# A change to a kernel

A Trainium2 kernel in raw Bass. Each change is traced through the code before it is run; then its result is given, and at the end why.

## The inputs

From the reference program:

~~~python
kernel_name = 'mk_gnn_ffn_d1_gnn_r8_4cca5f'
~~~

The reference program's inputs, by name, type and shape:

~~~text
x: float32 [6250, 256]
src: int32 [100000]
dst: int32 [100000]
edge_weight: float32 [100000]
L0_gnn_weight: float32 [32, 256]
L0_gnn_gamma: float32 [256]
L0_gnn_beta: float32 [256]
L0_ffn_W_gat: float32 [256, 16]
L0_ffn_att_src: float32 [4, 4]
L0_ffn_att_dst: float32 [4, 4]
L0_ffn_b_gat: float32 [16]
L0_ffn_ln_gamma: float32 [16]
L0_ffn_ln_beta: float32 [16]
L0_ffn_W1: float32 [4, 256, 512]
L0_ffn_b1: float32 [4, 512]
L0_ffn_W2: float32 [4, 512, 256]
L0_ffn_b2: float32 [4, 256]
L0_ffn_edge_index: int32 [2, 131072]
~~~

## The kernel

This version passes the check below. Parts that the changes do not touch are left out, as marked.

~~~python
import concourse.bass as bass
import concourse.mybir as mybir
from contextlib import ExitStack, contextmanager
P = 128
IDX = [[0, 1, 2, 3, 4, 5, 6, 7], [1, 0, 3, 2, 5, 4, 7, 6], [2, 3, 0, 1, 6, 7, 4, 5], [3, 2, 1, 0, 7, 6, 5, 4],
       [4, 5, 6, 7, 0, 1, 2, 3], [5, 4, 7, 6, 1, 0, 3, 2], [6, 7, 4, 5, 2, 3, 0, 1], [7, 6, 5, 4, 3, 2, 1, 0]]
SIGN = [[1, 1, 1, 1, 1, 1, 1, 1], [1, -1, 1, -1, 1, -1, -1, 1], [1, -1, -1, 1, 1, 1, -1, -1],
        [1, 1, -1, -1, 1, -1, 1, -1], [1, -1, -1, -1, -1, 1, 1, 1], [1, 1, -1, 1, -1, -1, -1, 1],
        [1, 1, 1, -1, -1, 1, -1, -1], [1, -1, 1, 1, -1, -1, 1, -1]]
BIG = 1e30
EPS = 1e-5
class Chain:
    def __init__(self, eng, sem):
        self.eng, self.sem, self.base, self.n, self.turn = eng, sem, 0, 0, None
    def value(self):
        return self.base + self.n if self.turn is None else self.turn + (self.base + self.n)
    def __call__(self, ins):
        self.mark(ins)
        self.wait()
    def mark(self, ins):
        ins.then_inc(self.sem, 1)
        self.n += 1
    def wait(self):
        self.eng.wait_ge(self.sem, self.value())
    @contextmanager
    def loop(self, first, end, per):
        self.base, self.n = self.base + self.n - first * per, 0
        with self.eng.Fori(first, end) as i:
            self.turn = i * per
            yield i
            assert self.n == per, (self.n, per)
        self.base, self.n, self.turn = self.base + end * per, 0, None
def gnn_moe(nc, x, src, dst, edge_weight, gnn_w, gnn_gamma, gnn_beta, w_gat, att_src, att_dst, b_gat,
            ln_gamma, ln_beta, w1, b1, w2, b2, edge_index, out):
    f32, bf16, i32, u32 = mybir.dt.float32, mybir.dt.bfloat16, mybir.dt.int32, mybir.dt.uint32
    ALU, ACT, AX = mybir.AluOpType, mybir.ActivationFunctionType, mybir.AxisListType
    N, D = x.shape
    NT = -(-N // P)
    NP = NT * P
    LAST = N - (NT - 1) * P
    E1 = src.shape[0]
    FULL = E1 // P
    REST = E1 - FULL * P
    ROWB = -(-(FULL + 1 + NT + 1) // P)
    STEPS = FULL + 1 + NT
    HS = 13
    TURNS = 32
    assert TURNS * 2 * HS >= STEPS and (TURNS + 1) * 2 * HS <= ROWB * P
    E2 = edge_index.shape[1]
    RUN = E2 // P
    GT = 4
    HT = 16
    RT = RUN // (2 * HT)
    assert RT == TURNS and RUN % (2 * HT) == 0
    CH = 2 * HT
    NE, FF = w1.shape[0], w1.shape[2]
    H = w_gat.shape[1] // NE
    HE = H * NE
    KD = D // P
    MF = FF // P
    TB = 2 * P
    FT = NP // TB
    assert FT * TB + P == NP and FT < TURNS and FT % 2 == 0
    LOADS = 7
    LN = NT // LOADS
    CT = 3
    LAG = 3
    N0 = CT + 2
    N1 = N0 + (NT - 1) // 2
    W = HE + 2 * H
    LF = H + HE
    SINK = E2
    def dram(name, shape, dt=f32):
        return nc.dram_tensor(name, shape, dt).ap()
# ... lines 75 to 85 left out
    with ctx:
        def sb(name, shape, dt=f32):
            return ctx.enter_context(nc.sbuf_tensor(name, shape, dt))
        def sem(name):
            return ctx.enter_context(nc.semaphore(name))
# ... lines 91 to 95 left out
        x3T = acc
        regC = sb("regC", [P, 2 * HS * (D + P)])
        rows = regC[:, 0:2 * HS * D].rearrange("p (a s d) -> p a s d", a=2, s=HS)
        onehot = regC[:, 2 * HS * D:2 * HS * (D + P)].rearrange("p (a s d) -> p a s d", a=2, s=HS)
        w1s = regC[:, 0:NE * KD * FF].rearrange("p (e k f) -> p e k f", e=NE, k=KD)
        w2s = regC[:, NE * KD * FF:NE * KD * FF + NE * MF * D].rearrange("p (e k f) -> p e k f", e=NE, k=MF)
# ... lines 102 to 104 left out
        EX = NE * (KD * FF + MF * D)
        EXB = EX + NE * D
        oltb = regC[:, EXB:EXB + GT * P].bitcast(bf16).rearrange("p (a b c) -> p a b c", a=2, b=GT)
        assert EXB + GT * P <= 2 * HS * (D + P)
        b2s = regC[0:1, EX:EX + NE * D].rearrange("p (e d) -> p e d", e=NE)
        RD = 3 * ROWB * P
# ... lines 111 to 113 left out
        before = regB[:, 3 * RD:3 * RD + ROWB * ROWB * P // 2].bitcast(bf16).rearrange("p (c k) -> p c k", c=ROWB)
# ... lines 115 to 123 left out
        regE = sb("regE", [P, 4 * ROWB * P + 16])
        stcol = regE[:, 0:RD].rearrange("p (q k) -> p q k", q=3)
        step_src = regE[:, RD:RD + ROWB * P].bitcast(u32)
        xin = regE[:, 0:2 * D].rearrange("p (a d) -> p a d", a=2)
# ... lines 128 to 155 left out
        iot = sb("iot", [P, P], i32)
        iof = sb("iof", [P, P])
        iob = sb("iob", [P, P], bf16)
        pidx = sb("pidx", [P, ROWB], i32)
# ... lines 160 to 165 left out
        ZC = 148
        ZR = (E2 + NP) * H // P // ZC
# ... lines 168 to 177 left out
        CB = -(-NP // 512)
# ... lines 179 to 188 left out
        jki = sb("jki", [P, ROWB], i32)
        wins = sb("wins", [1, 2 * TURNS, 16], i32)
        idxr = sb("idxr", [P, 2, 16], u32)
        cnt = sb("cnt", [P, NT])
# ... lines 193 to 241 left out
        YB = NT * D // ((NE + 1) * D)
        YR = YB + 2 * HS * (D + P) // ((NE + 1) * D)
        def ring(b):
            reg, k = (regB, b) if b < YB else (regC, b - YB)
            return reg[:, k * (NE + 1) * D:(k + 1) * (NE + 1) * D].rearrange("p (e d) -> p e d", e=NE + 1)
        bank = [ctx.enter_context(nc.psum_tensor(f"bank{i}", [P, 512], f32)) for i in range(8)]
        def slot(s):
            return bank[s % 7][:, 0:D]
        SB = HS - 7
        s_fill = sem("s_fill")
# ... lines 252 to 260 left out
        s_v = sem("s_v")
        s_idx, s_oh, s_hist, s_sel, s_step, s_acc = [sem(n) for n in ("s_idx", "s_oh", "s_hist", "s_sel", "s_step", "s_acc")]
        s_row = [sem("s_row0"), sem("s_row1")]
        s_zero, s_adz = sem("s_zero"), sem("s_adz")
        s_cnt, s_pre, s_t0 = sem("s_cnt"), sem("s_pre"), sem("s_t0")
        s_icol, s_lastk, s_lastd = sem("s_icol"), sem("s_lastk"), sem("s_lastd")
        s_bo, s_bn, s_bc, s_sdb, s_bnr, s_tanh = [sem(n) for n in ("s_bo", "s_bn", "s_bc", "s_sdb", "s_bnr", "s_tanh")]
        s_ol, s_r, s_t, s_trp, s_olt, s_eq, s_u, s_g, s_gm, s_pos = [
            sem(n) for n in ("s_ol", "s_r", "s_t", "s_trp", "s_olt", "s_eq", "s_u", "s_g", "s_gm", "s_pos")]
        s_scat = [sem("s_scat0"), sem("s_scat1")]
        s_xin = [sem("s_xin0"), sem("s_xin1")]
        s_x2d = [sem("s_x2d0"), sem("s_x2d1")]
        s_px, s_mvn, s_sdn, s_rsn, s_x2, s_x3, s_x3t, s_x3c, s_tabp, s_tab = [
            sem(n) for n in ("s_px", "s_mvn", "s_sdn", "s_rsn", "s_x2", "s_x3", "s_x3t", "s_x3c", "s_tabp", "s_tab")]
        s_wexp, s_noded, s_seidx, s_ads, s_srt, s_keys, s_k0, s_arow, s_adr = [
            sem(n) for n in ("s_wexp", "s_noded", "s_seidx", "s_ads", "s_srt", "s_keys", "s_k0", "s_arow", "s_adr")]
        s_gidx = sem("s_gidx")
        s_grow = [sem("s_grow0"), sem("s_grow1")]
        s_sc, s_ww, s_lc = sem("s_sc"), sem("s_ww"), sem("s_lc")
        s_lcd = [sem("s_lcd0"), sem("s_lcd1")]
        s_up, s_hh, s_dn, s_yo = sem("s_up"), sem("s_hh"), sem("s_dn"), sem("s_yo")
        s_yd = [sem("s_yd0"), sem("s_yd1")]
        s_cin, s_ctr, s_ce, s_cx, s_cb, s_cbt, s_fidx, s_frow, s_fe, s_fx, s_fst, s_fixed, s_esum = [
            sem(n) for n in ("s_cin", "s_ctr", "s_ce", "s_cx", "s_cb", "s_cbt", "s_fidx", "s_frow", "s_fe", "s_fx",
                             "s_fst", "s_fixed", "s_esum")]
        s_tt, s_begun, s_begun_v = [sem(n) for n in ("s_tt", "s_begun", "s_begun_v")]
        s_ma, s_mx, s_sqv, s_sqa = sem("s_ma"), sem("s_mx"), sem("s_sqv"), sem("s_sqa")
        s_yl = [sem(f"s_yl{i}") for i in range(YR)]
        s_cmb = sem("s_cmb")
        s_out = [sem(f"s_out{i}") for i in range(YR)]
        def each(ap, n):
            return ap.unsqueeze(2).to_broadcast([ap.shape[0], ap.shape[1], n])
        def every(ap, n):
            return ap.unsqueeze(1).to_broadcast([ap.shape[0], n, ap.shape[1]])
        block = ctx.enter_context(nc.Block())
        @block.sync
        def _(sp):
            sp.sem_inc(s_hist, 2)
            sp.sem_inc(s_hh, MF)
            sp.sem_inc(s_yo, 2)
            sp.sem_inc(s_acc, SB)
            sp.sem_inc(s_g, 3)
            sp.sem_inc(s_t, 1)
            sp.sem_inc(s_u, 1)
            sp.sem_inc(s_gm, 1)
            sp.sem_inc(s_px, 2)
            sp.sem_inc(s_x3, 1)
            sp.sem_inc(s_bc, 1)
            for s in s_x2d + s_lcd + s_yd:
                sp.sem_inc(s, 16)
            sp.wait_ge(s_fill, 1)
            with nc.allow_non_contiguous_dma(reason="short parameter vectors"):
                for q, a in ((0, src), (1, dst)):
                    fb = (ROWB - 1) * P
                    sp.dma_start(eint[:, 0:ROWB - 1, q, :], a[0:fb * P].rearrange("(c p e) -> p c e", p=P, e=P)).then_inc(s_edge, 16)
                    sp.dma_start(eint[0:FULL - fb, ROWB - 1, q, :], a[fb * P:FULL * P].rearrange("(p e) -> p e", e=P)).then_inc(s_edge, 16)
                    sp.dma_start(eint[FULL - fb:FULL - fb + 1, ROWB - 1, q, 0:REST], a[FULL * P:E1].rearrange("(a e) -> a e", a=1)).then_inc(s_edge, 16)
                sp.dma_start(erow[:, 0:ROWB - 1, 2, :], edge_weight[0:fb * P].rearrange("(c p e) -> p c e", p=P, e=P)).then_inc(s_edge, 16)
                sp.dma_start(erow[0:FULL - fb, ROWB - 1, 2, :], edge_weight[fb * P:FULL * P].rearrange("(p e) -> p e", e=P)).then_inc(s_edge, 16)
                sp.dma_start(erow[FULL - fb:FULL - fb + 1, ROWB - 1, 2, 0:REST], edge_weight[FULL * P:E1].rearrange("(a e) -> a e", a=1)).then_inc(s_edge, 16)
                for c in range(LOADS):
                    n0, n1 = c * LN, min((c + 1) * LN, NT - 1)
                    sp.dma_start(xa[:, n0:n1, :], x[n0 * P:n1 * P, :].rearrange("(n p) d -> p n d", p=P)).then_inc(s_x[c], 16)
                sp.dma_start(xa[0:LAST, NT - 1, :], x[(NT - 1) * P:N, :]).then_inc(s_x[LOADS - 1], 16)
                sp.dma_start(kint[:, :], edge_index[1, :].rearrange("(p t) -> p t", p=P)).then_inc(s_gat, 16)
                sp.dma_start(sint[:, :], edge_index[0, :].rearrange("(p t) -> p t", p=P)).then_inc(s_gat, 16)
                for g in range(4):
                    sp.dma_start(ham4[32 * g:32 * g + 32, :], gnn_w[:, :]).then_inc(s_par, 16)
                sp.dma_start(gam[:, :], gnn_gamma.rearrange("(m p) -> p m", p=P)).then_inc(s_par, 16)
                sp.dma_start(bet[:, :], gnn_beta.rearrange("(m p) -> p m", p=P)).then_inc(s_par, 16)
                sp.dma_start(wg[:, :, 0:HE], w_gat.rearrange("(k p) f -> p k f", p=P)).then_inc(s_par, 16)
                for q, a in ((0, att_src), (1, att_dst)):
                    sp.dma_start(attb[:, q, :], a.rearrange("h e -> (h e)").partition_broadcast(P)).then_inc(s_par, 16)
                for q, a in ((0, b_gat), (1, ln_gamma), (2, ln_beta)):
                    sp.dma_start(gatp[:, q, :], a.partition_broadcast(P)).then_inc(s_par, 16)
                for e in range(NE):
                    sp.dma_start(b1s[:, e, :], b1[e, :].rearrange("(m p) -> p m", p=P)).then_inc(s_par, 16)
            sp.wait_ge(s_rows, 1)
            sp.dma_start(rows_d.rearrange("(c p) w -> p c w", p=P), erow[:, :, :, :].rearrange("p c q e -> p c (q e)")).then_inc(s_rowsd, 16)
            for c in range(LOADS):
                sp.wait_ge(s_x1, c + 1)
                sp.dma_start(x1_d[c * LN * P:(c + 1) * LN * P, :].rearrange("(n p) d -> p n d", p=P),
                             xa[:, c * LN:(c + 1) * LN, :]).then_inc(s_x1d, 16)
            sp.wait_ge(s_win, 1)
            with nc.allow_non_contiguous_dma(reason="896 window numbers"):
                sp.dma_start(win_d.rearrange("(c p) -> p c", p=P), jki[:, :]).then_inc(s_wind, 16)
            sp.wait_ge(s_wind, 16)
            sp.dma_start(wins[:, :, 0:HS], win_d[0:2 * TURNS * HS].rearrange("(o a s) -> o a s", o=1, s=HS)).then_inc(s_wind, 16)
            sp.wait_ge(s_zero, 2)
            sp.dma_start(adst_d.rearrange("(p q t) h -> p q (t h)", p=P, q=ZR), every(zero[:, :], ZR)).then_inc(s_adz, 16)
            sp.dma_start(sorted_d.rearrange("(p q t) w -> p q (t w)", p=P, q=HT), every(zero[:, 0:P], HT)).then_inc(s_adz, 16)
            sp.dma_start(sums_d[SINK:SINK + 1, :], sinkrow[:, :]).then_inc(s_adz, 16)
            sp.wait_ge(s_step, 2 * HS * TURNS)
            for e in range(NE):
                sp.dma_start(w1s[:, e, :, :], w1[e].rearrange("(k p) f -> p k f", p=P)).then_inc(s_wexp, 16)
                sp.dma_start(w2s[:, e, :, :], w2[e].rearrange("(k p) f -> p k f", p=P)).then_inc(s_wexp, 16)
            sp.dma_start(b2s, b2.rearrange("(a e) d -> a e d", a=1)).then_inc(s_wexp, 16)
            def load_x(n, hf, rows_n=P):
                sp.wait_ge(s_px, n + 1)
                sp.dma_start(xin[0:rows_n, hf, :], x[bass.ds(n * P, rows_n), :]).then_inc(s_xin[hf], 16)
            def store_x2(n, hf):
                sp.wait_ge(s_x2, n + 1)
                sp.dma_start(x2_d[bass.ds(n * P, P), :], x2o[:, hf, :]).then_inc(s_x2d[hf], 16)
            with sp.Fori(0, (NT - 1) // 2) as i:
                load_x(i * 2, 0)
                load_x(i * 2 + 1, 1)
                store_x2(i * 2, 0)
                store_x2(i * 2 + 1, 1)
            load_x(NT - 1, 0, LAST)
            store_x2(NT - 1, 0)
            sp.wait_ge(s_tab, NT)
            sp.dma_start(node_d.rearrange("(n p) w -> p n w", p=P), tab[:, :, :]).then_inc(s_noded, 16)
            for hf in range(2):
                sp.wait_ge(s_scat[hf], 16 * HT * RT)
            sp.dma_start(pay[:, 0:RUN, :], sorted_d.rearrange("(p t) w -> p t w", p=P)).then_inc(s_srt, 16)
            with nc.allow_non_contiguous_dma(reason="one key of each partition"):
                sp.wait_ge(s_lastk, 1)
                sp.dma_start(lastkey_d, lastk[:, :]).then_inc(s_lastd, 16)
                sp.wait_ge(s_lastd, 16)
                sp.dma_start(keyp[1:P, :], lastkey_d[0:P - 1, :]).then_inc(s_lastd, 16)
            sp.wait_ge(s_ads, 16 * NT)
            sp.dma_start(adraw, adst_d[0:E2, :].rearrange("(p t) h -> p t h", p=P)).then_inc(s_adr, 16)
            def store_sums(t, hf):
                sp.wait_ge(s_lc, t + 1)
                sp.dma_start(sums_d[0:E2, :].rearrange("(p t) w -> p t w", p=P)[:, bass.ds(t * CH, CH), :],
                             lc[:, hf, :, :]).then_inc(s_lcd[hf], 16)
            def store_y(t):
                for a in range(2):
                    sp.wait_ge(s_yo, t * (2 * NE) + (2 * NE + 1 + a))
                    sp.dma_start(y_d[bass.ds(t * TB + a * P, P), :, :], yo[:, a, :, :]).then_inc(s_yd[a], 16)
            AHEAD = LAG + 1
            for t in range(AHEAD):
                store_y(t)
                if t >= LAG:
                    store_sums(t - LAG, (t - LAG) % 2)
            with sp.Fori(AHEAD // 2, FT // 2) as i:
                for hf in range(2):
                    store_y(i * 2 + hf)
                    store_sums(i * 2 + (hf - LAG), (hf - LAG) % 2)
            sp.wait_ge(s_yo, (2 * FT + 1) * NE + 2)
            sp.dma_start(y_d[FT * TB:FT * TB + P, :, :], yo[:, 0, :, :]).then_inc(s_yd[0], 16)
            for t in range(FT - LAG, TURNS):
                store_sums(t, t % 2)
            sp.wait_ge(s_yd[0], 16 * (FT + 2))
            sp.wait_ge(s_yd[1], 16 * (FT + 1))
            sp.wait_ge(s_x2d[0], 16 * (NT // 2 + 2))
            sp.wait_ge(s_x2d[1], 16 * (NT // 2 + 1))
            def store_out(k):
                m = P if k < NT - 1 else LAST
                sp.wait_ge(s_cmb, k + 1)
                sp.dma_start(out[k * P:k * P + m, :], ring(k % YR)[0:m, NE, :]).then_inc(s_out[k % YR], 16)
            LEAD = 4
            stored = 0
            for n in range(NT):
                b, m = n % YR, (P if n < NT - 1 else LAST)
                if n >= YR:
                    while stored < n - YR + LEAD:
                        store_out(stored)
                        stored += 1
                    sp.wait_ge(s_out[b], 16 * (n // YR))
                sp.dma_start(ring(b)[0:m, 0:NE, :], y_d[n * P:n * P + m, :, :]).then_inc(s_yl[b], 16)
                sp.dma_start(ring(b)[0:m, NE, :], x2_d[n * P:n * P + m, :]).then_inc(s_yl[b], 16)
            for k in range(stored, NT):
                store_out(k)
            for b in range(YR):
                sp.wait_ge(s_out[b], 16 * len(range(b, NT, YR)))
        @block.gpsimd
        def _(pool):
            pool.iota(iot[:, :], pattern=[[1, P]], base=0, channel_multiplier=0)
            pool.iota(iokb[:, :], pattern=[[1, ROWB * P]], base=0, channel_multiplier=0)
            pool.iota(pidx[:, :], pattern=[[P, ROWB]], base=0, channel_multiplier=1)
            pool.memset(ident[:, :], 0.0)
            pool.memset(above[:, :], 1.0)
            pool.memset(ones[:, :], 1.0).then_inc(s_cst, 1)
            pool.wait_ge(s_cst, 1)
            pool.affine_select(out=ident[:, :], in_=ident[:, :], compare_op=ALU.not_equal, fill=1.0, base=0,
                               pattern=[[-1, P]], channel_multiplier=1)
            pool.affine_select(out=above[:, :], in_=above[:, :], compare_op=ALU.is_gt, fill=0.0, base=0,
                               pattern=[[1, P]], channel_multiplier=-1).then_inc(s_cst, 1)
            pool.wait_ge(s_iku, 1)
            pool.wait_ge(s_rowsd, 16)
            for c in range(ROWB):
                pool.indirect_dma_start(strow[:, c, :, :].rearrange("p q e -> p (q e)"), None, rows_d,
                                        bass.IndirectOffsetOnAxis(ap=iku[:, c:c + 1], axis=0)).then_inc(s_strow, 16)
            pool.wait_ge(s_x1d, 16 * LOADS)
            with pool.Fori(0, TURNS) as i:
                for hf in range(2):
                    pool.wait_ge(s_idx, i * 2 + (hf + 1))
                    pool.sem_inc(s_begun, 1)
                    for s in range(HS):
                        pool.indirect_dma_start(rows[:, hf, s, :], None, x1_d,
                                                bass.IndirectOffsetOnAxis(ap=idxr[:, hf, s:s + 1], axis=0)
# ... lines 453 to 485 left out
            for s in s_lcd:
                pool.wait_ge(s, 16 * (TURNS // 2 + 1))
            pool.indirect_dma_start(frow[:, :], None, sums_d, bass.IndirectOffsetOnAxis(ap=fidx[:, :], axis=0)).then_inc(s_frow, 16)
            pool.wait_ge(s_fst, 1)
# ... lines 490 to 495 left out
        def _(act):
# ... lines 497 to 507 left out
            def olt_copy(g, par, tp):
                act.wait_ge(s_trp, g + 1)
                act.wait_ge(s_g, g + 2)
                one = bank[par][:, :].bitcast(bf16)[:, 0:GT * P]
                act.activation(oltb[:, par, :, :].rearrange("p a b -> p (a b)"), one, ACT.Copy)
                act.activation(olt[:, par, :, :].rearrange("p a b -> p (a b)"), one, ACT.Copy).then_inc(s_olt, 1)
            def rank(G, gi):
                act.wait_ge(s_r, G + 1)
                act.wait_ge(s_g, G + 1)
                act.activation(run4[:, gi, :, :].rearrange("p a b -> p (a b)"), bank[3][:, 0:GT * NT], ACT.Copy).then_inc(s_t, 1)
                olt_copy(G + 1, (gi + 1) % 2, None)
            def next_tanh(n):
                act.activation(tt[:, :, :], gnn[:, :, bass.ds(n * P, P)], ACT.Copy).then_inc(s_tt, 1)
            def node(n, hf, gi, turn, ahead=True):
                if gi == 0 and not (isinstance(n, int) and n == 0):
                    act.wait_ge(s_tabp, n)
                    act.activation(tab[:, bass.ds(n - 1, 1), :].rearrange("p a w -> p (a w)"), bank[7][:, 0:W], ACT.Copy).then_inc(s_tab, 1)
                if gi == 1:
                    act.wait_ge(s_mvn, n + 1)
# ... lines 527 to 531 left out
                if gi == 3:
                    act.wait_ge(s_x3t, n + 1)
                    act.activation(xt[:, :, :], bank[6][:, 0:D].rearrange("p (k n) -> p k n", k=KD), ACT.Copy)
                    act.activation(x3T[:, :, bass.ds(n * P, P)], bank[6][:, 0:D].rearrange("p (k n) -> p k n", k=KD),
                                   ACT.Copy).then_inc(s_x3c, 1)
            def gnn_block(b, w=512):
                act.wait_ge(s_bo, b + 1)
                for m in range(KD):
                    ins = act.activation(gnn[:, m, bass.ds(b * 512, w)], bank[5 + m][:, 0:w], ACT.Copy)
                ins.then_inc(s_bc, 1)
            def turn(i, extra):
# ... lines 543 to 564 left out
            NG = HT // GT
# ... lines 566 to 579 left out
            def gelu(i, e, m, T):
                act.wait_ge(s_up, i * (NE * MF) + (e * MF + m + 1))
                act.activation(hh[:, m, 0:T], bank[m][:, 0:T], ACT.Gelu, bias=b1s[:, e, m:m + 1], scale=1.0).then_inc(s_hh, 1)
            def outputs(i, e, halves=2):
                for a in range(halves):
                    act.wait_ge(s_dn, i * (2 * NE) + (halves * e + a + 1))
                    if e == 0:
                        act.wait_ge(s_yd[a], (i + 1) * 16)
                    act.activation(yo[:, a, e, :], bank[4 + a][:, 0:D], ACT.Copy).then_inc(s_yo, 1)
            def experts(i, halves=2):
                T = halves * P
# ... lines 591 to 602 left out
            def exponentials(i):
                act.wait_ge(s_sc, i + 1)
                act.activation(rr[:, :, :], sc2[:, :, :], ACT.Exp)
                act.activation(ww[:, :, :], sc[:, :, :], ACT.Exp).then_inc(s_ww, 1)
# ... lines 607 to 612 left out
            outputs(FT, NE - 1, 1)
            with act.Fori(FT - LAG, TURNS) as i:
                exponentials(i)
            act.wait_ge(s_ce, 1)
# ... lines 617 to 628 left out
        def _(dve):
            v = Chain(dve, s_v)
            fb = ROWB - 1
            dve.memset(xa[:, NT - 1, :], 0.0)
            dve.memset(eint[:, fb, 0, :], 0)
            dve.memset(eint[:, fb, 1, :], N - 1)
            dve.memset(erow[:, fb, 2, :], 0.0).then_inc(s_fill, 1)
            dve.memset(zero[:, :], 0.0).then_inc(s_zero, 1)
            dve.memset(eps[:, :], EPS)
            dve.memset(onesb[:, :], 1.0).then_inc(s_cstv, 1)
            dve.memset(lo[:, RUN:RUN + HT], 0.0)
            dve.memset(hi[:, RUN:RUN + HT], 0.0)
            dve.memset(keyp[0:1, :], -1.0)
            dve.memset(pay[:, RUN:RUN + CH, :], 0.0)
            dve.memset(sinkrow[:, H:W], 0.0)
            dve.memset(sinkrow[:, 0:H], -BIG).then_inc(s_zero, 1)
            dve.wait_ge(s_cst, 2)
            dve.tensor_copy(iof[:, :], iot[:, :])
            dve.tensor_copy(iob[:, :], iot[:, :])
            dve.tensor_copy(pidf[:, :], pidx[:, :])
            v(dve.tensor_copy(identb[:, :], ident[:, :]))
            dve.wait_ge(s_edge, 16 * 9)
            v.mark(dve.tensor_scalar(erow[:, :, 0, :], eint[:, :, 0, :], float(N - 1), 0.0, ALU.min, ALU.max))
            dve.tensor_copy(erow[:, :, 1, :], eint[:, :, 1, :]).then_inc(s_rows, 1)
            v(dve.tensor_single_scalar(lwin[:, :], eint[:, :, 1, P - 1], 7, ALU.arith_shift_right))
            v(dve.tensor_scalar(lv[:, :], lwin[:, :], 0.0, float(NT - 1), ALU.max, ALU.min))
            v(dve.scalar_tensor_tensor(lv[:, :], lv[:, :], 1.0, pidf[:, :], ALU.add, ALU.add))
            for c in range(ROWB):
                ins = dve.tensor_scalar(before[:, c, :], iokb[:, :], lv[:, c:c + 1], None, ALU.is_ge)
            ins.then_inc(s_bef, 1)
            def stats(c):
                dve.wait_ge(s_x[c], 16 if c < LOADS - 1 else 32)
                for n in range(c * LN, (c + 1) * LN):
                    ins = dve.bn_stats(st1[:, n, :], xa[:, n, :])
                v(ins)
                for n in range(c * LN, (c + 1) * LN):
                    ins = dve.bn_aggr(mv1[:, n, :], st1[:, n, :])
                ins.then_inc(s_mv1, 1)
            def norms(c):
                part = slice(c * LN, (c + 1) * LN)
                dve.wait_ge(s_sd1, c + 1)
                v(dve.reciprocal(rs1[:, part], sd1[:, part]))
                dve.scalar_tensor_tensor(nb1[:, part], mv1[:, part, 0], -1.0, rs1[:, part], ALU.mult, ALU.mult).then_inc(s_rs1, 1)
            WALK = 3
            for c in range(WALK):
                stats(c)
                if c:
                    norms(c - 1)
            dve.wait_ge(s_ik, 1)
            v(dve.tensor_copy(ikf[:, :], bank[0][:, 0:ROWB]))
            dve.tensor_copy(iku[:, :], ikf[:, :]).then_inc(s_iku, 1)
            v(dve.tensor_tensor(jkf[:, :], pidf[:, :], ikf[:, :], ALU.subtract))
            v(dve.tensor_scalar(jkf[:, :], jkf[:, :], float(NT - 1), float(P), ALU.min, ALU.mult))
            dve.tensor_copy(jki[:, :], jkf[:, :]).then_inc(s_win, 1)
            for c in range(WALK, LOADS):
                stats(c)
                norms(c - 1)
            norms(LOADS - 1)
            dve.wait_ge(s_strow, 16 * ROWB)
            for c in range(ROWB):
                ins = dve.tensor_scalar(strow[:, c, 1, :], strow[:, c, 1, :], jkf[:, c:c + 1], None, ALU.subtract)
            ins.then_inc(s_dl, 1)
            for q in range(3):
                dve.wait_ge(s_tr, q + 1)
                v.mark(dve.tensor_copy(stcol[:, q, 0:4 * P], bank[1 + 2 * q][:, :]))
                v.mark(dve.tensor_copy(stcol[:, q, 4 * P:ROWB * P], bank[2 + 2 * q][:, 0:(ROWB - 4) * P]))
            v.wait()
            v(dve.tensor_copy(step_src, stcol[:, 0, :]))
            dve.wait_ge(s_gat, 32)
            v.mark(dve.tensor_scalar(pay[:, 0:RUN, 1], sint[:, :], float(N - 1), 0.0, ALU.min, ALU.max))
            v(dve.tensor_scalar(pay[:, 0:RUN, 0], kint[:, :], 0.0, 2.0**33, ALU.is_lt, ALU.mult))
            v(dve.tensor_tensor(pay[:, 0:RUN, 0], pay[:, 0:RUN, 0], kint[:, :], ALU.add))
            v(dve.tensor_scalar(pay[:, 0:RUN, 0], pay[:, 0:RUN, 0], float(N), None, ALU.min))
            v(dve.tensor_copy(kint[:, :], pay[:, 0:RUN, 0]))
            v(dve.tensor_single_scalar(sint[:, :], kint[:, :], P - 1, ALU.bitwise_and))
            v(dve.tensor_copy(lo[:, 0:RUN], sint[:, :]))
            v(dve.tensor_single_scalar(sint[:, :], kint[:, :], 7, ALU.arith_shift_right))
            v(dve.tensor_copy(hi[:, 0:RUN], sint[:, :]))
            dve.wait_ge(s_par, 16 * 16)
            dve.memset(grow[:, :, :, :].rearrange("p a b c -> p (a b c)")[:, KD * D:], 0.0)
            S8 = D // 8
            for q in range(8):
                r = slice(32 * (q % 4), 32 * (q % 4) + 32)
                for p in range(8):
                    j = IDX[p][q]
                    dve.tensor_scalar(ham[r, q // 4, p * S8:(p + 1) * S8], ham4[r, j * S8:(j + 1) * S8],
                                      float(SIGN[p][q]), None, ALU.mult)
            for k in range(KD):
                for q in range(2):
                    v(dve.tensor_tensor(wt[:, :], wg[:, k, 0:HE], attb[:, q, :], ALU.mult))
                    v(dve.tensor_reduce(wg[:, k, HE + q * H:HE + (q + 1) * H], wt[:, :].rearrange("p (h e) -> p h e", h=H),
                                        AX.X, ALU.add))
            v(dve.memset(regB[:, :], 0.0))
            for hf in range(2):
                dve.tensor_copy(idxr[:, hf, 0:HS], step_src[:, hf * HS:(hf + 1) * HS]).then_inc(s_idx, 1)
            regs = [dve.alloc_register(f"win{s}") for s in range(HS)]
            dve.wait_ge(s_wind, 32)
            with dve.Fori(0, TURNS) as i:
                for hf in range(2):
                    dve.wait_ge(s_hist, i * 2 + (hf + 1))
                    at = i * CH + hf * HT
                    dve.tensor_tensor(ol[:, hf, :, :], every(iob[:, :], HT), each(lo[:, bass.ds(at, HT)], P), ALU.is_equal)
                    dve.tensor_tensor(oh[:, hf, :, :], every(iob[:, 0:NT], HT), each(hi[:, bass.ds(at, HT)], NT),
                                      ALU.is_equal).then_inc(s_oh, 1)
                    for s in range(HS):
                        k = i * (2 * HS) + (hf * HS + s)
                        ins = dve.tensor_scalar(onehot[:, hf, s, :], iof[:, :], stcol[:, 1, bass.ds(k, 1)],
                                                stcol[:, 2, bass.ds(k, 1)], ALU.is_equal, ALU.mult)
                    ins.then_inc(s_sel, 1)
                for hf in range(2):
                    dve.load(regs, wins[0:1, bass.ds(i * 2 + hf, 1), 0:HS])
                    for s in range(HS):
                        k = i * (2 * HS) + (hf * HS + s)
                        w = dve.snap(regs[s], min_val=0, max_val=(NT - 1) * P)
                        dve.wait_ge(s_step, k + 1)
                        dve.wait_ge(s_acc, k + SB)
                        dve.tensor_tensor(acc[:, :, bass.ds(w, P)], acc[:, :, bass.ds(w, P)],
                                          slot(s).rearrange("p (k n) -> p k n", k=KD), ALU.add).then_inc(s_acc, 1)
                    dve.tensor_copy(idxr[:, hf, 0:HS], step_src[:, bass.ds((i + 1) * (2 * HS) + hf * HS, HS)]).then_inc(s_idx, 1)
            dve.wait_ge(s_hist, 2 * TURNS + 2)
            v(dve.tensor_copy(cnt[:, :], bank[7][:, 0:NT]))
            dve.tensor_tensor(vcol[:, :], cnt[:, NT - 1:NT], above[:, LAST:LAST + 1], ALU.mult).then_inc(s_cnt, 1)
            dve.memset(totx[:, 0:1], 0.0)
            dve.wait_ge(s_pre, 1)
            v.mark(dve.tensor_copy(cnt[:, NT - 1:NT], vcol[:, :]))
            v.mark(dve.tensor_copy(runp[:, 1:2], bank[6][:, 128:129]))
            v(dve.tensor_copy(tots[:, :], bank[6][:, 64:64 + NT]))
            v(dve.tensor_tensor_scan(totx[:, 1:NT + 1], ones[:, 0:NT], tots[:, :], 0.0, ALU.mult, ALU.add))
            v(dve.tensor_tensor(basef[:, :], bank[6][:, 0:NT], totx[:, 0:NT], ALU.add))
            dve.tensor_copy(run4[:, GT - 1, GT - 1, :], basef[:, :]).then_inc(s_t0, 1)
            v(dve.tensor_tensor(runp[:, 1:2], runp[:, 1:2], totx[:, NT - 1:NT], ALU.add))
            v(dve.tensor_scalar(runp[:, 1:2], runp[:, 1:2], float(P - 1), 1.0 / P, ALU.add, ALU.mult))
            v(dve.tensor_scalar(runi[:, :], runp[:, 1:2], 0.5 / P - 0.5, 1.0, ALU.add, ALU.max))
            v(dve.tensor_copy(runp[:, 0:1], runi[:, :]))
            v.mark(dve.tensor_scalar(runp[:, 3:4], runp[:, 0:1], -1.0, float(RUN), ALU.mult, ALU.add))
            v(dve.reciprocal(runp[:, 1:2], runp[:, 0:1]))
            v(dve.tensor_scalar(runp[:, 2:3], runp[:, 1:2], 0.5, -0.5, ALU.mult, ALU.add))
            def partition_of(out, pos):
                return dve.tensor_scalar(out, pos, runp[:, 1:2], runp[:, 2:3], ALU.mult, ALU.add)
            def place(out, pos, part):
                return dve.scalar_tensor_tensor(out, part, runp[:, 3:4], pos, ALU.mult, ALU.add)
            def onehots(G, hf, gi):
                g0 = gi * GT
                dve.tensor_tensor(ol[:, hf, g0:g0 + GT, :], every(iob[:, :], GT), each(lo[:, bass.ds(G * GT, GT)], P), ALU.is_equal)
                dve.tensor_tensor(oh[:, hf, g0:g0 + GT, :], every(iob[:, 0:NT], GT), each(hi[:, bass.ds(G * GT, GT)], NT),
                                  ALU.is_equal).then_inc(s_ol, 1)
            for g in range(HT // GT - 1):
                onehots(g, 0, g)
            def gnn_stats(b, w=512):
                dve.wait_ge(s_bc, b + 2)
                for m in range(KD):
                    ins = dve.bn_stats(stb[:, m, bass.ds(b, 1), :].rearrange("p a s -> p (a s)"), gnn[:, m, bass.ds(b * 512, w)])
                ins.then_inc(s_bn, 1)
            NG = HT // GT
            def products(G, hf, gi):
                g0 = gi * GT
                dve.wait_ge(s_g, G + 3)
                dve.tensor_tensor(gm[:, :, :], bank[4][:, 0:GT * NT].rearrange("p (a b) -> p a b", a=GT),
                                  oh[:, hf, g0:g0 + GT, :], ALU.mult).then_inc(s_gm, 1)
            def sums(G, i, hf, gi, meanwhile=None):
                g0 = gi * GT
                dve.wait_ge(s_gm, G + 1)
                v.mark(dve.tensor_reduce(posf[:, :], gm[:, :, :], AX.X, ALU.add))
                if gi == 0 and not (isinstance(i, int) and i == 0):
                    dve.wait_ge(s_scat[hf], i * (16 * HT))
                dve.tensor_copy(payr[:, hf, g0:g0 + GT, :], pay[:, bass.ds(i * CH + (hf * HT + g0), GT), :])
                if meanwhile:
                    meanwhile()
                v.wait()
                v(partition_of(posq[:, :], posf[:, :]))
                place(posr[:, hf, g0:g0 + GT], posf[:, :], posq[:, :]).then_inc(s_pos, 1)
            def rank(i, hf, gi):
                G = i * (2 * NG) + (hf * NG + gi)
                ph, pg = hf if gi else 1 - hf, (gi - 1) % NG
                first = isinstance(i, int) and G == 0
                if not first:
                    products(G, ph, pg)
                dve.wait_ge(s_eq, G + 1)
                dve.tensor_tensor(ub[:, :, :], bank[2][:, :].rearrange("p (a b) -> p a b", a=GT), every(above[:, :], GT),
                                  ALU.mult).then_inc(s_u, 1)
                def ahead():
                    onehots(G + (NG - 1), hf if gi == 0 else 1 - hf, (gi - 1) % NG)
                if first:
                    ahead()
                else:
                    sums(G, i - 1 if hf == gi == 0 else i, ph, pg, ahead)
            def node(n, hf, gi):
                if gi == 0:
                    dve.wait_ge(s_px, n + 3)
                    v(dve.bn_stats(stn[:, :], bank[5][:, 0:D]))
                    dve.sem_inc(s_begun_v, 1)
                    dve.bn_aggr(mvn[:, :], stn[:, :]).then_inc(s_mvn, 1)
                if gi == 1:
                    dve.wait_ge(s_sdn, n + 1)
                    v(dve.reciprocal(rsn[:, :], sdn[:, :]))
                    dve.wait_ge(s_x2, n + 1)
                    dve.tensor_scalar(x3[:, hf, :], bank[5][:, 0:D], mvn[:, 0:1], rsn[:, :], ALU.subtract, ALU.mult).then_inc(s_x3, 1)
            def turn(i, extra):
                for hf in range(2):
                    for gi in range(NG):
                        n = i * 2 + (hf - 2 * N0)
                        rank(i, hf, gi)
                        if extra == "nodes" or (extra == "last" and hf == 0):
                            node(n, hf, gi)
                        if extra == "gnn" and gi % 2:
                            gnn_stats(i * 4 + (2 * hf + gi // 2))
                        if extra == "bn" and hf == 0 and gi == 1:
                            gnn_stats(CB - 1, N - (CB - 1) * 512)
                            dve.wait_ge(s_bn, CB)
# ... lines 838 to 846 left out
            RG = 2 * 2 * NG
# ... lines 848 to 855 left out
            turn(N1, "last")
            v(dve.tensor_scalar(t49[:, 0, :], cnt[:, :], 0.0, None, ALU.is_equal))
            v(partition_of(q49[:, :], basef[:, :]))
            v(place(t49[:, 1, :], basef[:, :], q49[:, :]))
            v(dve.tensor_scalar(t49[:, 2, :], iof[:, 0:NT], float(P), pidf[:, 0:1], ALU.mult, ALU.add))
            v(dve.scalar_tensor_tensor(t49[:, 2, :], t49[:, 2, :], float(E2), t49[:, 1, :], ALU.add, ALU.subtract))
            v(dve.tensor_tensor(t49[:, 2, :], t49[:, 2, :], t49[:, 0, :], ALU.mult))
# ... lines 863 to 884 left out
            dve.wait_ge(s_lastd, 32)
            v.mark(dve.tensor_tensor(keep[:, 1:RUN], pay[:, 1:RUN, 0], pay[:, 0:RUN - 1, 0], ALU.is_equal))
            v(dve.tensor_tensor(keep[:, 0:1], key0[:, :], keyp[:, :], ALU.is_equal))
            v.mark(dve.tensor_scalar(neg[:, :], keep[:, :], -1.0, BIG, ALU.add, ALU.mult))
            v(dve.tensor_scalar(same[:, :], pay[:, 0:RUN, 0], key0[:, :], None, ALU.is_equal))
            v(dve.tensor_reduce(nfirst[:, :], same[:, :], AX.X, ALU.add))
            v(dve.tensor_tensor(nfirst[:, :], nfirst[:, :], runp[:, 0:1], ALU.min))
# ... lines 892 to 903 left out
            def chunk(i, j):
# ... lines 905 to 914 left out
                for hf in range(2):
                    dve.tensor_copy(gidx[:, hf, :], pay[:, bass.ds((t + 1) * CH + hf * HT, HT), 1]).then_inc(s_gidx, 1)
                tc = bass.ds(t * CH, CH)
                v(dve.tensor_tensor(sc[:, :, :], hc[:, HE:HE + H, :], adst[:, :, tc], ALU.add))
                v(dve.scalar_tensor_tensor(sc[:, :, :], sc[:, :, :], 0.2, sc[:, :, :], ALU.mult, ALU.max))
# ... lines 920 to 942 left out
            def chunk_or_none(i, j):
                t, before_n = i * 2 + j, v.n
                with dve.If(gathered > t * CH):
                    chunk(i, j)
                with dve.Else():
                    dve.sem_inc(s_v, v.n - before_n)
                    dve.sem_inc(s_gidx, 2)
                    dve.sem_inc(s_sc, 1)
                    dve.wait_ge(s_ww, t + 1)
                    dve.sem_inc(s_lc, 1)
            per = 2 * (2 + 1 + 1 + 1 + H + 1 + 1 + 1 + 1 + H + HE + 1 + 1)
            with v.loop(0, TURNS // 2, per) as i:
                chunk_or_none(i, 0)
                chunk_or_none(i, 1)
            v.mark(dve.tensor_copy(cin[:, 0, 0:H], last[:, 0:H]))
            v.mark(dve.tensor_copy(cin[:, 0, H:LF].rearrange("p (h e) -> p h e", h=H), each(last[:, 0:H], NE)))
            v.mark(dve.tensor_copy(cin[:, 1, :], last[:, H:W]))
            v(dve.tensor_scalar(cf[:, 2:3], nfirst[:, :], runp[:, 0:1], None, ALU.is_equal))
            v(dve.tensor_tensor(cf[:, 2:3], cf[:, 2:3], keep[:, 0:1], ALU.mult))
            v(dve.tensor_scalar(cf[:, 2:3], cf[:, 2:3], -1.0, BIG, ALU.add, ALU.mult))
# ... lines 963 to 991 left out
            def h3(ap):
                return ap.rearrange("p (n h) -> p n h", h=H)
            def he(ap):
                return ap.rearrange("p (n f) -> p n f", f=HE)
            def bc(ap):
                return each(ap, NE)
            v(dve.tensor_tensor(h3(f4[0]), tab[:, :, HE:HE + H], tab[:, :, HE + H:W], ALU.add))
            v(dve.scalar_tensor_tensor(f4[0], f4[0], 0.2, f4[0], ALU.mult, ALU.max))
# ... lines 1000 to 1011 left out
            def g3(ap):
                return ap.rearrange("p (g e) -> p g e", e=NE)
            v.mark(dve.tensor_tensor(g3(fin[0]), g3(fin[0]), bc(f4[2]), ALU.mult))
            v(dve.tensor_tensor(g3(fin[1]), g3(fin[1]), bc(f4[3]), ALU.mult))
# ... lines 1016 to 1066 left out
        def _(pe):
# ... lines 1068 to 1080 left out
            pe.matmul(bank[7][:, 0:NT], zero[:, 0:P], zero[:, 0:NT], start=True, stop=False, skip_group_check=True)
            with pe.Fori(0, TURNS) as i:
                for hf in range(2):
                    pe.wait_ge(s_oh, i * 2 + (hf + 1))
                    for t in range(HT):
                        ins = pe.matmul(bank[7][:, 0:NT], ol[:, hf, t, :], oh[:, hf, t, :], start=False, stop=False, skip_group_check=True)
                    ins.then_inc(s_hist, 1)
                    pe.wait_ge(s_row[hf], (i + 1) * (16 * HS))
                    pe.wait_ge(s_sel, i * 2 + (hf + 1))
                    for s in range(HS):
                        pe.wait_ge(s_acc, i * (2 * HS) + (hf * HS + s + 1))
                        for m in range(KD):
                            ins = pe.matmul(slot(s)[:, m * P:(m + 1) * P], rows[:, hf, s, m * P:(m + 1) * P],
                                            onehot[:, hf, s, :], start=True, stop=True)
                        ins.then_inc(s_step, 1)
            pe.wait_ge(s_cnt, 1)
            pe.wait_ge(s_acc, 2 * HS * TURNS + SB)
            pe.matmul(bank[6][:, 0:NT], above[:, :], cnt[:, :], start=True, stop=True)
            pe.matmul(bank[6][:, 64:64 + NT], ones[:, :], cnt[:, :], start=True, stop=True)
            pe.matmul(bank[6][:, 128:129], ones[:, :], vcol[:, :], start=True, stop=True).then_inc(s_pre, 1)
            def gnn_block(b, w=512):
                pe.wait_ge(s_bc, b + 1)
                for m in range(KD):
                    for k in range(KD):
                        ins = pe.matmul(bank[5 + m][:, 0:w], ham[:, k, m * P:(m + 1) * P], acc[:, k, bass.ds(b * 512, w)],
                                        start=k == 0, stop=k == KD - 1)
                ins.then_inc(s_bo, 1)
            NG = HT // GT
            def transposes(hf, gi, par):
                for t in range(GT):
                    ins = pe.transpose(bank[par][:, :].bitcast(bf16)[:, t * P:(t + 1) * P], ol[:, hf, gi * GT + t, :], identb[:, :])
                ins.then_inc(s_trp, 1)
            def rank(i, hf, gi):
                G = i * (2 * NG) + (hf * NG + gi)
# ... lines 1115 to 1130 left out
            def places(G, hf, gi):
                g0 = gi * GT
                prev = run4[:, (gi - 1) % GT, GT - 1, :]
                pe.wait_ge(s_u, G + 1)
                pe.wait_ge(s_gm, G)
                for t in range(GT):
                    tb = prev if t == 0 else run4[:, gi, t - 1, :]
                    pe.matmul(bank[4][:, t * NT:(t + 1) * NT], olt[:, gi % 2, t, :], tb, start=True, stop=False, skip_group_check=True)
                    ins = pe.matmul(bank[4][:, t * NT:(t + 1) * NT], ub[:, t, :], oh[:, hf, g0 + t, :], start=False, stop=True,
                                    skip_group_check=True)
                ins.then_inc(s_g, 1)
            def node_rows(n):
                pe.wait_ge(s_x3c, n + 1)
                for k in range(KD):
                    ins = pe.matmul(bank[7][:, 0:W], xt[:, k, :], wg[:, k, :], start=k == 0, stop=k == KD - 1)
                ins.then_inc(s_tabp, 1)
# ... lines 1147 to 1198 left out
            def up(i, e, m, T):
                pe.wait_ge(s_hh, i * (NE * MF) + (e * MF + m + 1))
                for k in range(KD):
                    ins = pe.matmul(bank[m][:, 0:T], w1s[:, e, k, m * P:(m + 1) * P], x3T[:, k, bass.ds(i * TB, T)],
                                    start=k == 0, stop=k == KD - 1)
                ins.then_inc(s_up, 1)
            def down(i, e, halves=2):
                pe.wait_ge(s_hh, i * (NE * MF) + ((e + 2) * MF))
                for a in range(halves):
                    pe.wait_ge(s_yo, i * (2 * NE) + (halves * e + a + 3 - halves))
                    for k in range(MF):
                        pe.matmul(bank[4 + a][:, 0:D], hh[:, k, a * P:(a + 1) * P], w2s[:, e, k, :], start=k == 0, stop=False)
                    ins = pe.matmul(bank[4 + a][:, 0:D], ones[0:1, 0:P], b2s[0:1, e, :], start=False, stop=True)
                    ins.then_inc(s_dn, 1)
            def experts(i, halves=2):
                T = halves * P
                for e in range(NE):
                    up(i, e, 0, T)
                    up(i, e, 1, T)
                    if e:
                        down(i, e - 1, halves)
                    elif not (isinstance(i, int) and i == 0):
                        down(i - 1, NE - 1)
                    up(i, e, 2, T)
                    up(i, e, 3, T)
# ... lines 1224 to 1235 left out
_INS = ["x", "src", "dst", "edge_weight", "L0_gnn_weight", "L0_gnn_gamma", "L0_gnn_beta", "L0_ffn_W_gat",
        "L0_ffn_att_src", "L0_ffn_att_dst", "L0_ffn_b_gat", "L0_ffn_ln_gamma", "L0_ffn_ln_beta", "L0_ffn_W1",
        "L0_ffn_b1", "L0_ffn_W2", "L0_ffn_b2", "L0_ffn_edge_index"]
def kernel(**inputs):
# ... lines 1240 to 1245 left out
    for name in _INS:
        a = _np.ascontiguousarray(inputs[name])
        arrays[f"in_{name}_dram"] = a
        args.append(nc.dram_tensor(f"in_{name}_dram", a.shape, _mybir.dt.from_np(a.dtype), kind="ExternalInput").ap())
    shape = inputs["x"].shape
    args.append(nc.dram_tensor("out_0_dram", shape, _mybir.dt.float32, kind="ExternalOutput").ap())
    gnn_moe(nc, *args)
    r = _run(nc, [arrays], core_ids=[0])
    return r.results[0]["out_0_dram"]
~~~

## The check

Each version is built for the chip and then run in the instruction-level simulator with its race detector on. The run must end, and the outputs must be finite and agree with the reference within bounds. A version can fail by a data race, a semaphore race, a deadlock, NaN or inf, wrong values, a read of memory that it has not written, or a refusal by the build. The simulator fills memory that was never written with NaN and refuses most reads of bytes that still belong to an earlier tile. The race detector takes semaphore waits and drains, with what follows from them, as order. Queue order serves between TensorE's matmuls and transposes, except in the row-tile case below; on another engine it does not order a compute instruction's write after an earlier compute instruction's read, whatever the distance. It also counts as data races, when nothing orders them, two engines on one PSUM bank and 32-partition quadrant, reads included; two matmuls from different row tiles of one tiling mode into one bank and quadrant; and two Pool instructions in which different Q7 cores both read or both write the same 16 partitions, the cores being counted from each operand's start partition. A wait on an engine's compute instruction covers its earlier compute instructions. Most reads of SBUF or PSUM bytes last written under another tensor's name are refused, padding included.

## Change 1, to the kernel above

~~~diff
--- before.py
+++ after.py
@@ -719,8 +719,15 @@
                     v(dve.tensor_reduce(wg[:, k, HE + q * H:HE + (q + 1) * H], wt[:, :].rearrange("p (h e) -> p h e", h=H),
                                         AX.X, ALU.add))
             v(dve.memset(regB[:, :], 0.0))
+            def weighted(k, hf, s):
+                return dve.tensor_scalar(onehot[:, hf, s, :], iof[:, :], stcol[:, 1, bass.ds(k, 1)],
+                                         stcol[:, 2, bass.ds(k, 1)], ALU.is_equal, ALU.mult)
             for hf in range(2):
                 dve.tensor_copy(idxr[:, hf, 0:HS], step_src[:, hf * HS:(hf + 1) * HS]).then_inc(s_idx, 1)
+            for hf in range(2):
+                for s in range(HS):
+                    ins = weighted(hf * HS + s, hf, s)
+                ins.then_inc(s_sel, 1)
             regs = [dve.alloc_register(f"win{s}") for s in range(HS)]
             dve.wait_ge(s_wind, 32)
             with dve.Fori(0, TURNS) as i:
@@ -730,12 +737,6 @@
                     dve.tensor_tensor(ol[:, hf, :, :], every(iob[:, :], HT), each(lo[:, bass.ds(at, HT)], P), ALU.is_equal)
                     dve.tensor_tensor(oh[:, hf, :, :], every(iob[:, 0:NT], HT), each(hi[:, bass.ds(at, HT)], NT),
                                       ALU.is_equal).then_inc(s_oh, 1)
-                    for s in range(HS):
-                        k = i * (2 * HS) + (hf * HS + s)
-                        ins = dve.tensor_scalar(onehot[:, hf, s, :], iof[:, :], stcol[:, 1, bass.ds(k, 1)],
-                                                stcol[:, 2, bass.ds(k, 1)], ALU.is_equal, ALU.mult)
-                    ins.then_inc(s_sel, 1)
-                for hf in range(2):
                     dve.load(regs, wins[0:1, bass.ds(i * 2 + hf, 1), 0:HS])
                     for s in range(HS):
                         k = i * (2 * HS) + (hf * HS + s)
@@ -744,6 +745,8 @@
                         dve.wait_ge(s_acc, k + SB)
                         dve.tensor_tensor(acc[:, :, bass.ds(w, P)], acc[:, :, bass.ds(w, P)],
                                           slot(s).rearrange("p (k n) -> p k n", k=KD), ALU.add).then_inc(s_acc, 1)
+                        ins = weighted(k + 2 * HS, hf, s)
+                    ins.then_inc(s_sel, 1)
                     dve.tensor_copy(idxr[:, hf, 0:HS], step_src[:, bass.ds((i + 1) * (2 * HS) + hf * HS, HS)]).then_inc(s_idx, 1)
             dve.wait_ge(s_hist, 2 * TURNS + 2)
             v(dve.tensor_copy(cnt[:, :], bank[7][:, 0:NT]))
~~~

### Trace

1. The hunks in order.
 - Before the loop: a helper `weighted(k, hf, s)` writes `onehot[:, hf, s, :]` from `iof` and `stcol`. Two preloads of 13 calls each follow, each ending in `s_sel` +1.
 - In the loop: the block that built the 13 onehots from the current `k`, with its `s_sel` increment, goes. The second `for hf in range(2):` goes too, so one half does ol/oh, load and adds.
 - After each add: `weighted(k + 2 * HS, hf, s)`, and after 13 of them `s_sel` +1, before the `idxr` copy.

2. Sizes. `s_par` is waited to 16 * 16. The printed loads are 4 (gnn_w), 2 (gam, bet), 1 (wg), 2 (att), 3 (gatp) and NE (b1), so 12 + NE = 16 and NE = 4. `ham` takes 8 groups of 32 rows over `q // 4`, so KD = 2 and D = 256. `up` runs m = 0..3, so MF = 4 and FF = 512. HS = 13, TURNS = 32, ROWB = 7 (896 window numbers).

3. Does the PE still see the right onehot? It waits `s_sel >= i*2 + hf + 1`. The preload gives 1 and 2. Turn 0 half 0 needs 1, half 1 needs 2. Turn 1 half 0 needs 3, given after turn 0 half 0 has written k = 26..38 into half 0. Turn 31 half 1 needs 64, given by turn 30 half 1. Content: in turn 0, slot (hf, s) receives k + 26, which is turn 1's k. In turn 16, k = 416 + hf*13 + s leads to turn 17's 442 + hf*13 + s. The values and counts match.

4. Is `onehot` overwritten while the PE still reads it? The write follows `dve.wait_ge(s_step, k + 1)`, and step k's last matmul carries that increment. The earlier matmul m = 0 is covered by the same wait. This write after read is ordered.

5. Is `stcol` indexed in bounds? The largest index is 831 + 26 = 857, below 896. Columns 0:512 and 512:896 of each q are copied and then waited through `v.wait()`. `xin` overlaps `regE[:, 0:512]`, which belongs to q = 0, while the helper reads q = 1 and 2 (columns 896 to 2687). Closed for those printed views.

6. Can the merged halves deadlock? Turn 0 half 0: `s_hist` starts at 2, so the wait for 1 passes and `s_oh` reaches 1. The PE does the histogram, has `s_sel` 1, and steps 0..12 need `s_acc` 1..13. It starts at 6, and each DVE add k waits for step k + 1 only. Step 6 needs `s_acc` 7, which add 0 gives after step 0. Half 1's `s_oh` comes after half 0's adds, and none of those needs a half 1 step. In the last turn the waits are of the same form. No cycle.

7. Is the reuse of `idxr` and `ol`/`oh` disturbed? The `idxr[:, hf]` copy still follows the adds of that half. Those wait on steps, and the PE had waited `s_row[hf]` for the full 16 * 13 increments. `ol`/`oh` half hf is rewritten behind `s_hist >= i*2 + hf + 1`, which with the start of 2 means that the preceding turn's use of this half is finished. Both hold.

8. Are the operands legal? The helper is the removed `tensor_scalar`, with the same SBUF views and fp32 [P,1] scalars. The preload passes a Python integer to `bass.ds`, as the printed code does elsewhere, for example `store_y(t)` for t in 0..3.

9. What happens in turn 31, where the helper writes for a turn that never comes? `onehot` lies in `regC` columns 6656..9983. SP executes `sp.wait_ge(s_step, 2 * HS * TURNS)`, that is 832, and then loads the expert weights into `regC`. w1s takes columns 0..4095, w2s 4096..8191, and `b2s = regC[0:1, EX:EX + NE * D]` takes 8192..9215 of partition 0. Half 1 slots start at 6656 + 13*128 = 8320, so slot (1, s) is 8320 + 128s onwards.

10. Is every such helper write complete before step 831 completes? The PE's step 831 waits `s_acc >= 31*26 + 13 + 12 + 1 = 832`. With the initial 6, that is 826 adds, so adds 0..825. A wait on an engine's compute instruction covers its earlier compute instructions, so helpers that follow adds up to 824 are ordered before step 831. That closes all of half 0, hence all overlap with w2s, and closes half 1 slots 0..5 (k = 819..824).

11. The helper after add 825 remains. It is 825 = 31*26 + 13 + 6, hence slot (1, 6), columns 8320 + 768 = 9088 to 9215. It is issued after add 825, whose increment is the one that releases step 831. Nothing makes the PE or SP wait for it: `s_sel` value 66 comes only after slot 12, and no printed wait in this phase needs 65 or 66. The DMA of b2 writes row 0 up to column 9215, which includes 9088..9215. The DVE write and this DMA write share 128 floats on partition 0, with no semaphore path from one to the other.

12. Was this closed by the removed form? There the last onehot was written before the `s_sel` that the PE waited on in turn 31, so step 831's semaphore covered every onehot write. The change takes that away. In time the DVE write would normally land well before three earlier weight transfers and b2, but the detector takes only waits and drains as order, and SP's waits do not include it.

13. Slots 7..12 (columns 9216..9983) lie beyond b2s. Slots 7..10 overlap `oltb` (9216..9727), which ACT writes behind `s_trp`. The transposes depend on DVE's later `ol` production, so that overlap has a natural DVE predecessor, although PE's rank lines are left out. It is not needed for the finding.

14. Weighing: the values, counts and bounds hold, and no hang appears. The unordered pair is the turn 31 write of `onehot[:, 1, 6, :]` against the b2 DMA into `regC`, present on every schedule as missing order. A data race is forecast.

Verdict before the run: it fails with a data race (chance of passing: 7 in 100).

### Result

The version failed with a data race.

~~~text
RaceCondition: Single-core race (core 0)
WRITE(regC) without proper synchronization with prior op WRITE(regC) which is DVE instruction #2114, but this WRITE is only synchronized with DVE instructions through #2113. The current op is SDMA packets on HWDGE queue of SP (qSPDynamicHW) engines 0 (#56 on engine 0).
Prior Instruction I-3324 : DVE TensorScalarPtr out=[dt.float32@regC_set+9088:[[9984, 128], [1, 128]]] in=[dt.float32@iof_set:[[128, 128], [1, 128]], dt.float32@regE_set:R[DVE_tmp_3329][[3600, 128], [1, 1]], dt.float32@regE_set:R[DVE_tmp_3335][[3600, 128], [1, 1]]] op0=AluOpType.is_equal reverse0=False op1=AluOpType.mult reverse1=False apply_transpose=False is_tensor_scalar_addr=False is_scalar_tensor_tensor=False is_tensor_tensor_scan=False negate_second_output=False 
Current Instruction I-138 :  SP DMACopy out=[dt.float32@regC_set+8192:[[9984, 1], [1, 1024]]] in=[dt.float32@in_L0_ffn_b2_dram_set:[[1024, 1], [1, 1024]]] queue=qSPDynamicHW mode=Copy oob_is_err=True cce_op=AluOpType.bypass single_packet=False ant_dge_precooked=True  update:S[s_wexp]+=16
~~~

## Trying a fix

Step 11 found it: DVE instruction #2114, the `regC+9088` write, is slot (1, 6) after add 825, against the b2 load at 8192..9215. SP's order ends at #2113, so it needs a wait for `s_sel` at `2 * TURNS + 2`, the count after the last onehot.

~~~diff
--- before.py
+++ after.py
@@ -352,4 +352,5 @@
             sp.dma_start(sums_d[SINK:SINK + 1, :], sinkrow[:, :]).then_inc(s_adz, 16)
             sp.wait_ge(s_step, 2 * HS * TURNS)
+            sp.wait_ge(s_sel, 2 * TURNS + 2)
             for e in range(NE):
                 sp.dma_start(w1s[:, e, :, :], w1[e].rearrange("(k p) f -> p k f", p=P)).then_inc(s_wexp, 16)
~~~

The preloads give 2 and the loop 64, so 66 is reached exactly when slot (1, 12) of turn 31 is written, and the b2 load comes after every onehot write. DVE needs nothing from SP's later lines to reach it, so no cycle appears. The remaining risk is a second race of the same late writes with ACT's `oltb`, or of their `stcol` reads with a left-out view of `regE`; both seem small. Chance of passing: 88 in 100.

The patched version passed the check.

The run confirms that the wait for `s_sel` at 66 removes the race and brings no deadlock or second fault in the simulator; the patched version was not run on a chip. The patch cures the fault and keeps the whole change. It orders slightly more than it must: the `w1s` and `w2s` loads also wait, though step 10 clears them already. The same wait just before the `b2s` load would do by the printed code; no run tested that.

## Why change 1 failed

The rule, from the check and borne out by the message, is that a wait on an engine's compute instruction covers that instruction and its earlier compute instructions, not the next. A wait on the consumer's last step therefore proves only the producer instructions which that step, or the consumer's instructions before it, had to wait for, and what is ordered before those.

Before the change, the PE waited for turn 31's `s_sel` before its steps, which covered every onehot write.

On a chip the hazard is real in kind: the Trainium skill's architecture page calls unsynchronised access to one memory a hazard. A late DVE write would spoil the last 128 b2 values of expert 3. The short DVE write would very likely land first; not run, so harm is unclear.

The trace in hindsight. The forecast of a data race was right, by the right cause. Steps 10 and 11 decided it, and the message confirms both the address and the boundary between covered and uncovered DVE instructions.

Step 12 is false in "three earlier weight transfers": the loop issues two per expert with NE = 4, so eight precede b2, and no printed wait orders b2 behind them.

Step 6 is false in "only": besides `s_step`, each add also waits `dve.wait_ge(s_acc, k + SB)`. The DVE's own earlier adds and the initial 6 meet that wait. It is also one off in naming step k + 1: with the steps counted from 0, as they are there, `s_step` at k + 1 means that step k is done. The finding of no cycle stands.

Step 13's view that the `oltb` overlap is safe leaned partly on left-out PE lines. The patched version also writes those slots, and its pass settles that doubt for that version in the checker, as it does the doubts on values, deadlock and bounds in steps 3 to 8.

To carry over. When a loop is changed to prepare buffers one turn ahead, follow the last turn's surplus writes and check that the wait guarding the region's next use covers them, not merely the last consumer. Count exactly which producer instruction that consumer's semaphore proves.
